# A change to a kernel

A Trainium2 kernel in Tile. Each change is traced through the code before it is run; then its result is given, and at the end why.

## The inputs

The reference program's inputs, by name, type and shape:

~~~text
L0_attn_a_x: float32 [4, 1024, 128]
L0_attn_a_w_in: float32 [128, 128]
L0_attn_a_w_x: float32 [128, 96]
L0_attn_a_w_dt: float32 [64, 128]
L0_attn_a_b_dt: float32 [128]
L0_attn_a_A_log: float32 [128, 16]
L0_attn_a_Dp: float32 [128]
L0_attn_b_w_in: float32 [128, 384]
L0_attn_b_b_in: float32 [384]
L0_attn_b_w_conv: float32 [384, 1, 3]
L0_attn_b_b_conv: float32 [384]
L0_attn_b_w1: float32 [3, 64]
L0_attn_b_b1: float32 [64]
L0_attn_b_w2: float32 [64, 64]
L0_attn_b_b2: float32 [64]
L0_attn_b_w3: float32 [64, 128]
L0_attn_b_filt_bias: float32 [128]
L0_attn_b_w_out: float32 [128, 128]
L0_attn_b_b_out: float32 [128]
L0_ffn_Wr: float32 [128, 8]
L0_ffn_br: float32 [8]
L0_ffn_W1: float32 [8, 128, 128]
L0_ffn_b1: float32 [8, 128]
L0_ffn_W2: float32 [8, 128, 128]
L0_ffn_b2: float32 [8, 128]
~~~

## The kernel

This version passes the check below. Parts that the changes do not touch are left out, as marked.

~~~python
from contextlib import ExitStack
import concourse.bass as bass
import concourse.tile as tile
from concourse import mybir
from concourse.masks import make_identity
from concourse._compat import with_exitstack
F32 = mybir.dt.float32
BF16 = mybir.dt.bfloat16
I32 = mybir.dt.int32
AF = mybir.ActivationFunctionType
ALU = mybir.AluOpType
AX = mybir.AxisListType
PSUM = bass.MemoryType.PSUM
DRAM = bass.MemoryType.DRAM
P = 128
EPS = 1e-5
DT_MIN = 0.001
DT_MAX = 0.1
QUADS = 4
NOWHERE = 1 << 16
BIG = 2.0 ** 100
MISC = 4
SPINS = False
RANKS = {
    "carries": 14.5625, "clear": 18.3125, "decays": -4.25, "decays_sent": -8.5, "expert": -0.4375,
    "fetch": 1.75, "filters": 12.875, "for_hyena": 10.5, "for_routes": -2.875, "head_stats": -2.875,
    "hyena": 0.5625, "hyena_norm": -1.125, "products": -5.5, "route": -4.4375, "scans": -0.1875,
    "ssm_head": -6.5625, "sums": -0.625, "vectors": -2.6875, "weights": -2.9375, "head_stats0": -3,
    "head_stats1": 3.875, "head_stats2": -2.375, "head_stats3": -0.5, "ssm_head0": -6.6875, "ssm_head1": 2,
    "ssm_head2": 4.375, "ssm_head3": 13.4375, "decays_sent0": -4.8125, "decays_sent1": -9.75,
    "decays_sent2": -8.5625, "decays_sent3": -1.5, "decays_sent4": -8.5, "decays0": 1.875, "decays1": 4.3125,
    "decays2": 13.125, "decays3": 15.9375, "decays4": 10.75, "scans0": -4, "scans1": -0.3125,
    "scans2": 0.4375, "scans3": 1, "scans4": 1.1875, "carries0": 11.75, "carries1": 14, "carries2": 14.6875,
    "carries3": 11.5625, "carries4": 14.3125, "products0": 12.125, "products1": -5.3125, "products2": -5.6875,
    "products3": -5.625, "products4": 15.375, "sums0": 3.125, "sums1": 8.75, "sums2": 13.6875,
    "sums3": 0.6875, "sums4": 2.1875, "clear0": 15.1875, "route00": 10.4375, "route01": 13.1875,
    "route02": -4.4375, "route03": 3.25, "route04": 4.125, "expert00": 3.375, "expert01": 2.75,
    "expert02": 0.5625, "expert03": 3.5625, "expert04": -0.5, "expert05": 0.25, "expert06": 3.375,
    "expert07": -0.4375, "clear1": 17.875, "route10": -0.0625, "route11": 1.0625, "route12": 4, "route13": 4,
    "route14": 22.625, "expert10": 23.375, "expert11": 4.8125, "expert12": 22.875, "expert13": 23.125,
    "expert14": 5.0625, "expert15": 5.1875, "expert16": 5.125, "expert17": 23.1875, "fetch0": -0.75,
    "fetch1": 1.8125, "fetch2": 4.5, "hyena_norm0": 4.125, "hyena00": -14.5, "hyena01": -15.5625,
    "hyena_norm1": -0.625, "hyena10": -0.125, "hyena11": -21.5, "hyena_norm2": -0.9375, "hyena20": 1.125,
    "hyena21": 0.5625, "hyena_norm3": 3.5, "hyena30": 4.1875, "hyena_norm4": 5.75, "hyena41": 4.5625,
}
ALL_EXPERTS = ((3, 4), (4,))
TAPS_ON_VECTOR = (0,)
FB_ON_VECTOR = True
RESIDUAL_ON_VECTOR = (3, 4)
B_OUT_ON_POOL = True
RINGS = {'hid': 5, 'xeT': 3, 'eo': 4, 'xe': 3}
ON_VECTOR = 10
class Mark:
    def __init__(self):
        self.at = self.on = None
class Buf:
    def __init__(self, ring, turn, t):
        self.ring, self.turn, self.t = ring, turn, t
    def back(self, at):
        self.ring.back[self.turn] = at
class Ring:
    def __init__(self, n, make):
        self.make, self.back = make, [0.0] * n
    def next_free(self, n):
        times = sorted(t for t in self.back if t is not None)
        return times[n - 1] if len(times) >= n else None
    def take(self):
        turn = min((t, i) for i, t in enumerate(self.back) if t is not None)[1]
        self.back[turn] = None
        return Buf(self, turn, self.make(turn))
class Op:
    def __init__(self, on, time, after=None, take=(), free=(), lag=0.0, mark=None):
        self.on, self.time, self.after = on, time, after
        self.take, self.free, self.lag, self.mark = take, free, lag, mark
class Weave:
    def __init__(self):
        self.until = {}
        self.parts = []
        self.said = []
    def add(self, rank, gen, name=""):
        part = [rank, gen, None, None, name]
        self.parts.append(part)
        self.move(part, None)
    def move(self, part, value):
        try:
            part[2] = part[1].send(value)
        except StopIteration:
            self.parts.remove(part)
    def begin(self, part):
        op = part[2]
        at = max(self.until.get(u, 0.0) for u in op.on)
        for m in [part[3]] if op.after is None else op.after:
            m = m or part[3]
            if m is None:
                continue
            if m.at is None:
                return None
            at = max(at, m.at + (0.0 if m.on == op.on[0] else 0.15))
        for ring in set(op.take):
            t = ring.next_free(op.take.count(ring))
            if t is None:
                return None
            at = max(at, t)
        return at
    def choose(self):
        found = [(part, at) for part in self.parts if (at := self.begin(part)) is not None]
        assert found, "no part can go on"
        part, at = min(found, key=lambda f: f[1] + f[0][0])
        while True:
            fits = [
                f for f in found
                if f[0] is not part and not f[0][2].take and set(f[0][2].on) & set(part[2].on) - {"X"}
                and f[1] < at and f[1] + f[0][2].time <= at
            ]
            if not fits:
                return part, at
            part, at = min(fits, key=lambda f: f[1] + f[0][0])
    def run(self):
        while self.parts:
            part, at = self.choose()
            op = part[2]
            for u in op.on:
                if u != "X":
                    self.until[u] = at + op.time
            m = op.mark or Mark()
            m.at, m.on = at + op.time + op.lag, op.on[0]
            for b in op.free:
                (b() if callable(b) else b).back(m.at)
            self.said.append((at, op.on, op.time, part[4]))
            part[3] = m
            self.move(part, (m, [ring.take() for ring in op.take]))
@with_exitstack
def kernel_body(
    ctx: ExitStack,
    tc: tile.TileContext,
    x: bass.AP,
    a_w_in: bass.AP,
    a_w_x: bass.AP,
    a_w_dt: bass.AP,
    a_b_dt: bass.AP,
    a_A_log: bass.AP,
    a_Dp: bass.AP,
    b_w_in: bass.AP,
    b_b_in: bass.AP,
    b_w_conv: bass.AP,
    b_b_conv: bass.AP,
    b_w1: bass.AP,
    b_b1: bass.AP,
    b_w2: bass.AP,
    b_b2: bass.AP,
    b_w3: bass.AP,
    b_filt_bias: bass.AP,
    b_w_out: bass.AP,
    b_b_out: bass.AP,
    f_Wr: bass.AP,
    f_br: bass.AP,
    f_W1: bass.AP,
    f_b1: bass.AP,
    f_W2: bass.AP,
    f_b2: bass.AP,
    out: bass.AP,
):
    nc = tc.nc
    V, S, G, T, SP = nc.vector, nc.scalar, nc.gpsimd, nc.tensor, nc.sync
    NB, SEQ, D = x.shape
    NT = SEQ // P
    HALF = 512
    NH = SEQ // HALF
    TPH = HALF // P
    NS = a_A_log.shape[1]
    CG = P // NS
    NG = D // CG
    IG = NG // QUADS
    R = a_w_dt.shape[0]
    E = f_Wr.shape[1]
    CAP = NB * SEQ // E
    TPE = CAP // P
    FW = b_w2.shape[0]
    DT_SPAN = DT_MAX - DT_MIN
    STREAMS = (0, 2)
    LAST = NB - 1
    GATE, HOME, KEEP = D, D + 1, D + 2
    ROW = (D, D + 2 + D)
    UNITS = [(b, tuple(range(NH))) for b in range(LAST)] + [(LAST, (h,)) for h in range(NH)]
    assert D == P and NS * CG == P and NH == 2
    ctx.enter_context(tc.manual_schedule(engines={e.engine for e in (V, S, T, SP)}))
    const = ctx.enter_context(tc.tile_pool(name="const", bufs=1))
    work = ctx.enter_context(tc.tile_pool(name="work", bufs=1))
    small = ctx.enter_context(tc.tile_pool(name="small", bufs=4))
    dram = ctx.enter_context(tc.tile_pool(name="dram", bufs=1, space=DRAM))
    pmisc = ctx.enter_context(tc.tile_pool(name="pmisc", bufs=1, space=PSUM))
    pinp = ctx.enter_context(tc.tile_pool(name="pinp", bufs=1, space=PSUM))
    pacc = ctx.enter_context(tc.tile_pool(name="pacc", bufs=1, space=PSUM))
    if SPINS:
        pspin = ctx.enter_context(tc.tile_pool(name="pspin", bufs=1, space=PSUM))
    def ring(name, shape, n, pool=work, dtype=F32):
        n = RINGS.get(name, n)
        return Ring(n, lambda i: pool.tile(shape, dtype, tag=f"{name}{i}", name=f"{name}{i}", bufs=1))
    misc = ring("misc", [P, HALF], MISC, pmisc)
    acc = ring("acc", [P, HALF], 2, pacc)
    inps = ring("inp", [P, NH, HALF], 1, pinp)
    wide = [P, SEQ]
    bars = ring("bar", wide, 5)
    hss = xe1s = ring("hs", [P, TPE * ROW[1]], 6)
    xTss = gots = ring("xTs", wide, 3)
    heads_r = hyenas_r = ring("head", [P, SEQ + 2], 4)
    Css = ring("Cs", wide, 2)
    yts = ring("yt", wide, 1)
    xns = ring("xn", [P, NT, D], 1)
    rTs = ring("rT", wide, 1)
    rows_1 = ring("row1", [P, NT, ROW[1]], 2)
    rows_sps = ring("rows_sp", [D, SEQ], 2, dram)
    rows_r = ring("row", wide, 2)
    xes = ring("xe", [P, TPE, D], 3)
    xeTs = ring("xeT", [P, CAP], 2)
    hids = sqs = ring("hid", [P, CAP], 3)
    eos = ring("eo", [P, TPE, D], 2)
    m01s = ring("m01", [3 * E, HALF], 2, dtype=BF16)
    losses = ring("loss", [E, HALF], 2, dtype=BF16)
    weave = Weave()
    part = weave.add
    S.preload_act_table_set("natural_log_exp_and_others")
    landed = {}
    loading = [1.5]
    def arrives(name, size):
        loading[0] += max(0.15, size / 250.0)
        m = Mark()
        m.at, m.on = loading[0] + 1.6, "Q"
        landed[name] = m
    x_sb = const.tile([P, NB, NT, D], F32, name="x_sb")
    def load_x(b, h):
        ts = slice(h * TPH, (h + 1) * TPH)
        SP.dma_start(out=x_sb[:, b, ts], in_=x[b].rearrange("(t p) d -> p t d", p=P)[:, ts])
        arrives(("x", b, h), 256)
    for h in range(NH):
        load_x(0, h)
    def load(shape, src, name):
        t = const.tile(shape, F32, name=name)
        SP.dma_start(out=t, in_=src)
        size = 4
        for n in shape:
            size *= n
        arrives(name, size / 1024.0)
        return t
    w_in = load([D, D], a_w_in, "w_in")
    w_x = load([D, R + 2 * NS], a_w_x, "w_x")
    w_dt = load([R, D], a_w_dt, "w_dt")
    A_dn = load([D, NS], a_A_log, "A_dn")
    Dp_bc = load([D, D], a_Dp.partition_broadcast(D), "Dp_bc")
    row_srcs = [
        ("b_dt", a_b_dt, 1),
        ("b_out", b_b_out, 1),
        ("b_in", b_b_in, b_b_in.shape[0] // P),
        ("b_conv", b_b_conv, b_b_conv.shape[0] // P),
        ("filt_bias", b_filt_bias, 1),
        ("b1", f_b1, E),
    ]
    NROW = sum(n for _, _, n in row_srcs)
    rows = const.tile([NROW, P], F32, name="rows")
    at, r0 = {}, 0
    for name, src, n in row_srcs:
        flat = src.rearrange("a b -> (a b)") if len(src.shape) == 2 else src
        S.dma_start(out=rows[r0 : r0 + n, :], in_=flat.rearrange("(n p) -> n p", p=P))
        at[name] = r0
        r0 += n
    landed["rows"] = Mark()
    landed["rows"].at, landed["rows"].on = 7.0, "Q"
    for b in range(1, NB):
        for h in range(NH):
# ... lines 270 to 282 left out
    hw_in = hw_b.t[:, 0 : b_w_in.shape[1]]
    SP.dma_start(out=hw_in, in_=b_w_in)
    arrives("hw_in", 192)
    W1 = load([D, E, D], f_W1.rearrange("e d f -> d e f"), "W1")
    W2 = load([D, E, D], f_W2.rearrange("e f d -> f e d"), "W2")
    weave.until["Q"] = loading[0]
    pool_last = {"firm": None, "loose": []}
    def behind(i, loose=False):
        def edge(to):
            tc.add_manual_dep(
                i.ins, to.ins.name,
                mybir.DependencyInfo(mybir.DependencyClass.NoSync, mybir.DependencyReason.DATA), reason="order",
            )
        if pool_last["firm"] is not None:
            edge(pool_last["firm"])
        if loose:
# ... lines 299 to 304 left out
    ident = const.tile([P, P], F32, name="ident")
    make_identity(nc, ident)
    one_col = const.tile([P, 1], F32, name="one_col")
    G.memset(one_col, 1.0)
    ones_bf = const.tile([P, HALF], BF16, name="ones_bf")
    G.memset(ones_bf, 1.0)
    sel = const.tile([P, IG, P // QUADS], F32, name="sel")
    G.memset(sel, 0.0)
    round_ = const.tile([P, P], F32, name="round")
    G.tensor_copy(round_[:, 0 : P // 2], ident[:, P // 2 :])
    G.tensor_copy(round_[:, P // 2 :], ident[:, 0 : P // 2])
    tri = const.tile([P, P], BF16, name="tri")
    G.memset(tri, 1.0)
    G.affine_select(tri, tri, pattern=[[1, P]], compare_op=ALU.is_ge, fill=0.0, base=0, channel_multiplier=-1)
    first_i = const.tile([P, E], I32, name="first_i")
    G.iota(first_i, pattern=[[-1, E]], base=E, channel_multiplier=0)
    queue_i = const.tile([P, E], I32, name="queue_i")
    G.iota(queue_i, pattern=[[CAP, E]], base=-NOWHERE, channel_multiplier=0)
    zeros_bf = const.tile([P, (NT + 1) * E], BF16, name="zeros_bf")
    G.memset(zeros_bf, 0.0)
    zeros = const.tile([P, D], F32, name="zeros")
    G.memset(zeros, 0.0)
    home = const.tile([P, NB * NT], I32, name="home")
    G.iota(home, pattern=[[P, NB * NT]], base=0, channel_multiplier=1)
    empty = const.tile([P, 1, ROW[1]], F32, name="empty")
    G.memset(empty, 0.0)
    nowhere = const.tile([P, 1], I32, name="nowhere")
    G.iota(nowhere, pattern=[[0, 1]], base=NOWHERE, channel_multiplier=0)
    G.tensor_copy(empty[:, :, HOME].bitcast(I32), nowhere)
    mean_f = const.tile([P, P], F32, name="mean_f")
    G.memset(mean_f, 1.0 / D)
    own = const.tile([E, E], BF16, name="own")
    G.memset(own, 1.0)
    G.affine_select(own, own, pattern=[[1, E]], compare_op=ALU.is_equal, fill=0.0, base=0, channel_multiplier=-1)
    of_c = const.tile([P, CG], F32, name="of_c")
    V.tensor_reduce(of_c, ident.rearrange("p (g c) -> p c g", c=CG), AX.X, ALU.add)
    of_g = const.tile([P, NG], F32, name="of_g")
# ... lines 342 to 344 left out
    first = const.tile([P, E], F32, name="first")
    V.tensor_copy(first, first_i)
    queue = const.tile([P, E], F32, name="queue")
    V.tensor_copy(queue, queue_i)
    pool_last["firm"] = None
    weave.until["V"] = weave.until["G"] = 3.0
    cols = const.tile([P, NROW], F32, name="cols")
    def col(name, i=0):
        return cols[:, at[name] + i : at[name] + i + 1]
    ready = {k: Mark() for k in ("cols", "wz", "A_rep", "A_pair", "wB", "wC", "wD", "route", "hyena", "toep", "b2_3")}
    def in_three(name, out, src, n):
        rest, part32 = (small.tile([E, P], F32, name=k, bufs=1)[0:n, :] for k in ("rest", "part32"))
        behind(G.tensor_copy(rest, src))
        for k in range(3):
            behind(G.tensor_copy(out[:, k, :], rest))
            if k < 2:
                behind(G.tensor_copy(part32, out[:, k, :]))
                behind(G.tensor_tensor(rest, rest, part32, ALU.subtract))
    less_b = const.tile([D, 1], F32, name="less_b")
    b_u = const.tile([D, 1], F32, name="b_u")
    of_gb = const.tile([D, NG], F32, name="of_gb")
    b_out_bc = const.tile([P, D], F32, name="b_out_bc")
    b_out_r = const.tile([1, 3, P], BF16, name="b_out_r")
    b2_3 = const.tile([E, 3, D], BF16, name="b2_3")
    b2_k = const.tile([3, E, D], BF16, name="b2_k")
    b2_ke = const.tile([3 * E, D], BF16, name="b2_ke")
    A_rep = const.tile([D, NS, CG], F32, name="A_rep")
    A_pair = const.tile([P, NG], F32, name="A_pair")
    A_min = const.tile([P, NG], F32, name="A_min")
    wz = const.tile([D, P], F32, name="wz")
    wB = const.tile([D, P], F32, name="wB")
    wC = const.tile([D, P], F32, name="wC")
    wD = const.tile([D, D], F32, name="wD")
    wD_round = const.tile([D, D], F32, name="wD_round")
    def weights():
        _, (s,) = yield Op("T", 0.0, after=[], take=[rows_r])
        A_own, wB_rep, wC_rep = (s.t[:, k * P : (k + 1) * P].rearrange("d (n c) -> d n c", c=CG) for k in range(3))
        w_inT, lowT = s.t[:, 3 * P : 4 * P], s.t[0:R, 4 * P : 5 * P]
        _, (p,) = yield Op("T", 0.3, after=[landed["w_in"]], take=[misc])
# ... lines 384 to 386 left out
        _, (p,) = yield Op("T", 0.3, after=[None, landed["w_x"]], take=[misc])
# ... lines 388 to 390 left out
        _, (p,) = yield Op("T", 0.4, after=[None, landed["w_dt"]], take=[misc])
# ... lines 392 to 400 left out
        _, (p,) = yield Op("T", 0.45, take=[misc], after=[None, ready["cols"]])
# ... lines 402 to 418 left out
    def vectors():
        _, (p,) = yield Op("T", 0.3, after=[landed["rows"]], take=[misc])
        T.transpose(p.t[:, :NROW], rows, ident[:NROW, :NROW])
        yield Op("V", 0.4, free=[p], mark=ready["cols"])
        V.tensor_copy(cols, p.t[:, :NROW])
        V.tensor_scalar_mul(less_b, col("b_dt"), -1.0)
        V.tensor_scalar_add(b_u, col("b_dt"), DT_MIN / DT_SPAN)
        V.tensor_scalar_mul(of_gb, of_g, b_u)
    Wr_c = const.tile([P, E + 1], F32, name="Wr_c")
    centre = const.tile([P, P], F32, name="centre")
    b_str = const.tile([P, 3, 2], F32, name="b_str")
    b_edge = const.tile([P, 2, 2], F32, name="b_edge")
    hw_k = const.tile([D, 2 - len(TAPS_ON_VECTOR), 3, D], F32, name="hw_k")
    hw_keep = const.tile([D, max(1, len(TAPS_ON_VECTOR)), D], F32, name="hw_keep")
    fb_diag = None if FB_ON_VECTOR else const.tile([P, P], F32, name="fb_diag")
    place_of = {j: k for js in (TAPS_ON_VECTOR, [j for j in range(2) if j not in TAPS_ON_VECTOR]) for k, j in enumerate(js)}
    toep = const.tile([P, 2 * P], F32, name="toep")
    def for_routes():
        _, (p,) = yield Op("T", 0.3, after=[landed["Wr"]], take=[misc])
# ... lines 438 to 446 left out
        for k in range(3):
            SP.dma_start(out=b2_ke[k * E : (k + 1) * E, :], in_=b2_3[:, k, :])
            SP.dma_start(out=b2_k[k : k + 1].rearrange("k e d -> k (e d)"), in_=b2_3[:, k, :])
    def for_hyena():
        yield Op("Q", 0.3, after=[landed["W2"]], lag=2.0)
        if B_OUT_ON_POOL:
            SP.dma_start(out=b_out_bc, in_=b_b_out.partition_broadcast(P))
        else:
            b_out0 = small.tile([1, P], F32, name="b_out0", bufs=1)
            SP.dma_start(out=b_out0, in_=b_b_out.rearrange("(n p) -> n p", p=P))
            yield Op("GL", 2.0)
            in_three("b_out", b_out_r, b_out0, 1)
        yield Op("V", 1.4, after=[ready["cols"], landed["w_conv"]])
        for j, s in enumerate(STREAMS):
            first_tap = b_str[:, 0, j : j + 1]
            V.scalar_tensor_tensor(b_edge[:, j, 0:1], col("b_in", s), w_conv[:, s, 2:3], col("b_conv", s), ALU.mult, ALU.add)
            V.scalar_tensor_tensor(b_edge[:, j, 1:2], col("b_in", s), w_conv[:, s, 1:2], b_edge[:, j, 0:1], ALU.mult, ALU.add)
            V.scalar_tensor_tensor(first_tap, col("b_in", s), w_conv[:, s, 0:1], b_edge[:, j, 1:2], ALU.mult, ALU.add)
        if not FB_ON_VECTOR:
            yield Op("G", 0.3)
            behind(G.tensor_scalar_mul(fb_diag, ident, col("filt_bias")))
        for j, s in enumerate(STREAMS):
            if j in TAPS_ON_VECTOR:
                yield Op("G", 0.4, after=[None, landed["hw_in"]], mark=ready["hyena"] if j == 1 else None)
# ... lines 471 to 486 left out
    def filters():
        def silu(name, z_ps, bias):
            yield Op("V", 0.2)
            z = small.tile([FW, 1], F32, name=f"z{name}", bufs=1)
            V.tensor_tensor(z, z_ps.t[:FW, 0:1], bias, ALU.add)
            yield Op("A", 0.2, free=[z_ps])
            e = small.tile([FW, 1], F32, name=f"e{name}", bufs=1)
# ... lines 494 to 497 left out
            h = small.tile([FW, 1], F32, name=f"h{name}", bufs=1)
            V.tensor_tensor(h, z, e, ALU.mult)
            return h
        _, (s,) = yield Op("V", 0.5, take=[rows_r])
        padded, h2_bc, decay = s.t[:, 0 : 3 * P], s.t[0:FW, 3 * P : 4 * P], s.t[:, 4 * P : 5 * P]
        pos = small.tile([3, 1], F32, name="pos", bufs=1)
        V.memset(pos, 0.0)
        V.memset(padded, 0.0)
        _, (p,) = yield Op("T", 0.2, after=[None, landed["fb_bc"]], take=[misc])
        T.matmul(p.t[:FW, 0:1], w1, pos, start=True, stop=True)
        h1 = yield from silu("1", p, fb1)
        _, (p,) = yield Op("T", 0.2, take=[misc])
        T.matmul(p.t[:FW, 0:1], w2, h1, start=True, stop=True)
        h2 = yield from silu("2", p, fb2)
        yield Op("V", 0.3)
        V.tensor_copy(h2_bc, h2.to_broadcast([FW, P]))
        yield Op("A", 0.6)
        S.activation(decay, fb_bc, AF.Abs)
        S.activation(decay, decay, AF.Exp, scale=-0.0)
        _, (p,) = yield Op("T", 0.4, take=[misc])
        T.matmul(p.t[:, :D], h2_bc, w3, start=True, stop=True)
        yield Op("V", 0.3, free=[p])
        V.tensor_tensor(padded[:, P : 2 * P], p.t[:, :D], decay, ALU.mult)
        yield Op("Q", 0.8, lag=2.0, free=[s])
        skew = dram.tile([P, 3 * P], F32, name="skew")
        SP.dma_start(out=skew, in_=padded)
        yield Op("Q", 0.6, lag=2.0, mark=ready["toep"])
        SP.dma_start(
            out=toep,
            in_=bass.AP(skew.tensor, skew.offset + P, [[3 * P - 1, P], [1, 2 * P]]),
        )
    def halves():
        return [Mark() for _ in range(NH)]
    x_at = [[[landed["x", b, h] for h in range(NH)]] + [halves() for _ in range(3)] for b in range(NB)]
    chosen = [const.tile([P, NB, NT, E], BF16, name=f"mask{i}") for i in range(2)]
    slots = const.tile([P, NB, NT], I32, name="slot")
    gates = const.tile([P, NB, NT], F32, name="gate")
    masked = [[Mark() for _ in UNITS] for _ in range(2)]
    sent = [dram.tile([E * CAP, ROW[i]], F32, name=f"sent{i}") for i in range(2)]
    made = dram.tile([E * CAP + 1, D], F32, name="made")
    cleared = [[Mark() for _ in range(4)] for _ in range(2)]
    joined = [[Mark() for u in range(len(UNITS)) if u not in ALL_EXPERTS[i]] for i in range(2)]
    stored = [Mark() for _ in range(E)]
    join_of = [dict(zip([u for u in range(len(UNITS)) if u not in ALL_EXPERTS[i]], joined[i])) for i in range(2)]
    kept_out = {(b, h): Mark() for u, (b, hs) in enumerate(UNITS) for h in hs if u not in ALL_EXPERTS[1]}
    had = [[const.tile([P, E], F32, name=f"had{i}{u}") for u in range(len(UNITS))] for i in range(2)]
    counted = [[Mark() for _ in UNITS] for _ in range(2)]
    def clear(layer):
        n = ROW[layer]
        flat = sent[layer].rearrange("(p k) d -> p k d", p=P)
        src = empty[:, 0] if layer else zeros
        k_n = flat.shape[1] // 4
        for k in range(4):
            yield Op("Q", 2.2 + 2.2 * layer, after=[landed["W2"]], lag=2.0, mark=cleared[layer][k])
            SP.dma_start(
                out=flat[:, k * k_n : (k + 1) * k_n],
                in_=src.unsqueeze(1).to_broadcast([P, k_n, n]),
            )
            if k == 0 and layer == 0:
                SP.dma_start(out=made[E * CAP : E * CAP + 1, :], in_=zeros[0:1, 0:D])
    def tiles(hs):
        return range(hs[0] * TPH, (hs[-1] + 1) * TPH)
    COPIES = {"head": NB, "h8": LAST, "h4": NH, "r8": LAST, "r4": NH}
    def x_tile(b):
        return lambda t: x_sb[:, b, t, :]
    def stats(who, x_of, hs, after, mark=None):
        ts = tiles(hs)
        n, t0 = len(ts), ts[0]
        mv = small.tile([P, n, V.BN_AGGR_DIM], F32, name=f"mv_{who}", bufs=COPIES[who])
        for h in hs:
            yield Op("V", 1.15, after=[after[h]])
            st = small.tile([P, TPH, V.BN_STATS_DIM], F32, name="st", bufs=1)
            for i, t in enumerate(tiles((h,))):
                V.bn_stats(st[:, i, :], x_of(t))
            for i, t in enumerate(tiles((h,))):
                V.bn_aggr(mv[:, t - t0, :], st[:, i, :])
        return (yield from deviations(who, n, mv[:, :, 1], mv[:, :, 0], "VL", mark))
    def deviations(who, n, var, mean, on, mark=None):
        yield Op(on, 0.2)
        v = small.tile([P, n], F32, name=f"v_{who}", bufs=COPIES[who])
        V.tensor_scalar_add(v, var, EPS)
        yield Op("A", 0.4)
        r = small.tile([P, n], F32, name=f"r_{who}", bufs=COPIES[who])
        S.activation(r, v, AF.Ln)
        S.activation(r, r, AF.Exp, scale=-0.5)
        m, _ = yield Op("VL", 0.95, mark=mark)
        q = small.tile([P, n], F32, name=f"q{n}", bufs=1)
        V.tensor_tensor(q, r, r, ALU.mult)
        V.tensor_tensor(q, q, v, ALU.mult)
        V.tensor_scalar(q, q, -0.5, 1.5, ALU.mult, ALU.add)
        V.tensor_tensor(r, r, q, ALU.mult)
        shift = small.tile([P, n], F32, name=f"shift_{who}", bufs=COPIES[who])
        V.scalar_tensor_tensor(shift, mean, -1.0, r, ALU.mult, ALU.mult)
        return r, shift, m
    def apply(out, x_of, hs, r, shift, after, on="A", marks=None):
        marks = marks or {h: Mark() for h in hs}
        t0 = hs[0] * TPH
        for h in hs:
            yield Op("VL" if on == "V" else "A", TPH * (0.25 if on == "V" else 0.4), after=after, mark=marks[h])
            for t in tiles((h,)):
                i = t - t0
                if on == "V":
                    V.tensor_scalar(out[:, i, :], x_of(t), r[:, i : i + 1], shift[:, i : i + 1], ALU.mult, ALU.add)
                else:
                    S.activation(out[:, i, 0:D], x_of(t), AF.Identity, scale=r[:, i : i + 1], bias=shift[:, i : i + 1])
        return marks
    def flip(dst, src_of, hs, after, on="A", free=(), to=0):
        marks = {}
        for h in hs:
            _, (p,) = yield Op("T", 0.52, after=[after[h]], take=[misc], free=free if h == hs[-1] else ())
            for k in range(TPH):
                T.transpose(p.t[:, k * P : (k + 1) * P], src_of(h * TPH + k), ident)
            marks[h], _ = yield Op(on, 0.57 if on == "A" else 0.65, free=[p])
            (S.copy if on == "A" else V.tensor_copy)(dst[:, to + h * HALF : to + (h + 1) * HALF], p.t)
        return marks
    def half(h):
        return slice(h * HALF, (h + 1) * HALF)
    def marks(n):
        return [Mark() for _ in range(n)]
    heads = [dict(rows=Mark(), u=Mark(), B=Mark(), C=Mark(), xT=Mark(), norm=Mark()) for _ in range(NB)]
    spans = [dict(bar_in=marks(NG), bars=marks(NG), hs=marks(NG), prods=marks(NG), bar_b={}, hs_b={}) for _ in UNITS]
    carry = const.tile([P, NG], F32, name="carry")
    carried = marks(NG)
    order = [(i, q) for i in range(IG) for q in range(QUADS)]
    def head_stats(b):
        H = heads[b]
        H["r"], H["shift"], _ = yield from stats("head", x_tile(b), tuple(range(NH)), x_at[b][0], H["norm"])
    def ssm_head(b):
        H = heads[b]
        both = range(NH)
        quick = "V" if b == 0 else "A"
        _, (xn, xT) = yield Op(quick, 0.0, after=[H["norm"]], take=[xns, xTss])
# ... lines 630 to 632 left out
        _, (mag, sp) = yield Op("A", 0.0, take=[heads_r, heads_r])
# ... lines 634 to 648 left out
        stored_sp, (rw,) = yield Op("Q", 2.2, take=[rows_sps], lag=2.0, mark=H["rows"])
        SP.dma_start(out=rw.t, in_=sp.t[:, 0:SEQ])
        H["rows_b"] = rw
        _, (du,) = yield Op("V", 0.0, take=[heads_r], after=[])
# ... lines 653 to 667 left out
    def width(hs):
        return len(hs) * HALF
    def decays_sent(u):
        (b, hs), U = UNITS[u], spans[u]
        H = heads[b]
        for k, (i, q) in enumerate(order):
            g = q * IG + i
            m, (bar,) = yield Op("Q", 1.1 * len(hs), after=[H["rows"]], take=[bars], lag=2.0, mark=U["bar_in"][k])
            rw = H["rows_b"].t
            SP.dma_start(
                out=bar.t[:, : width(hs)],
                in_=bass.AP(rw.tensor, rw.offset + g * CG * SEQ + hs[0] * HALF, [[0, NS], [SEQ, CG], [1, width(hs)]]),
            )
            U["bar_b"][k] = bar
            if k == NG - 1 and hs[-1] == NH - 1:
                yield Op("X", 0.0, free=[H["rows_b"]])
    def decays(u):
        (b, hs), U = UNITS[u], spans[u]
        for k, (i, q) in enumerate(order):
            g = q * IG + i
            yield Op("A", 0.28 + 0.48 * len(hs), after=[U["bar_in"][k], ready["A_pair"]], mark=U["bars"][k])
            bar = U["bar_b"][k].t[:, : width(hs)]
            S.activation(bar, bar, AF.Exp, scale=A_pair[:, g : g + 1], bias=A_min[:, g : g + 1])
    def scans(u):
        (b, hs), U = UNITS[u], spans[u]
        H = heads[b]
        before = [H["B"], H["u"], ready["A_rep"]]
        _, (inp,) = yield Op("V", 0.0, take=[inps], after=before)
        for i, h in enumerate(hs):
            last = h == NH - 1
            _, (p,) = yield Op("T", 0.9, after=before, take=[misc], free=[H["du_b"]] if last else [])
# ... lines 699 to 702 left out
        for k in range(NG):
# ... lines 704 to 711 left out
            U["hs_b"][k] = hst
            if u == len(UNITS) - 1 and k >= NG - ON_VECTOR:
                yield Op("VL", 0.69, after=[None, H["C"]], free=[H["C_b"]] if k == NG - 1 else [], mark=U["prods"][k])
                V.tensor_tensor(hst.t[:, :w], hst.t[:, :w], H["C_b"].t[:, hs[0] * HALF : hs[0] * HALF + w], ALU.mult)
    def carries(u):
        (b, hs), U = UNITS[u], spans[u]
        if hs[-1] < NH - 1:
            for k in range(NG):
                yield Op("A", 0.2, after=[U["hs"][k]], mark=carried[k])
                S.copy(carry[:, k : k + 1], U["hs_b"][k].t[:, width(hs) - 1 : width(hs)])
    def products(u):
        (b, hs), U = UNITS[u], spans[u]
        H = heads[b]
        n = NG - ON_VECTOR if u == len(UNITS) - 1 else NG
        w, c0 = width(hs), hs[0] * HALF
        for k in range(n):
            goes_on = hs[-1] < NH - 1
            yield Op("GL", 0.14 + 1.09 * len(hs), after=[U["hs"][k], H["C"]] + ([carried[k]] if goes_on else []),
                     free=[H["C_b"]] if k == NG - 1 and not goes_on else [], mark=U["prods"][k])
            hst = U["hs_b"][k].t[:, :w]
            behind(G.tensor_tensor(hst, hst, H["C_b"].t[:, c0 : c0 + w], ALU.mult))
    def sums(u):
        (b, hs), U = UNITS[u], spans[u]
        H = heads[b]
        yield Op("T", 0.0, after=[H["xT"], ready["wD"]])
        _, ys = yield Op("T", 0.9 * len(hs), take=[acc] * len(hs), free=[H["xT_b"]] if hs[-1] == NH - 1 else [])
        ys = dict(zip(hs, ys))
        for h in hs:
            T.matmul(ys[h].t, wD_round if h else wD, H["xT_b"].t[:, half(h)], start=True, stop=False, skip_group_check=True)
        n = 2 if len(hs) == 2 else 4
        for k in range(0, NG, n):
            yield Op("T", 1.0, after=U["prods"][k : k + n], free=[lambda j=j: U["hs_b"][j] for j in range(k, k + n)])
            for h in hs:
                for j in range(k, k + n):
                    i, q = order[j]
                    c = slice((q + 2 * h) % QUADS * 32, (q + 2 * h) % QUADS * 32 + 32)
                    T.matmul(
                        ys[h].t[c, :], sel[:, i, :], U["hs_b"][j].t[:, half(h - hs[0])],
                        start=False, stop=(i == IG - 1), skip_group_check=True, tile_position=(0, c.start),
                    )
        _, (yt,) = yield Op("A", 0.0, take=[yts])
# ... lines 753 to 756 left out
        for h in hs:
            on_v = u in RESIDUAL_ON_VECTOR
            _, (p,) = yield Op("T", 0.9 if on_v else 1.78, after=[outs[h]], take=[misc], free=[yt] if h == hs[-1] else [])
            xs = x_sb[:, b, h * TPH : (h + 1) * TPH, :].rearrange("p t d -> p (t d)")
            if not on_v:
                T.matmul(p.t, ident, xs, start=True, stop=False, skip_group_check=True)
            for k in range(TPH):
                t = h * TPH + k
                T.matmul(p.t[:, k * P : (k + 1) * P], yt.t[:, t * P : (t + 1) * P], round_ if h else ident,
                         start=on_v, stop=True, skip_group_check=True)
            if on_v:
                yield Op("V", 0.69, free=[p], mark=x_at[b][1][h])
# ... lines 769 to 772 left out
    def per_token(a):
        return a.unsqueeze(2).to_broadcast([P, a.shape[1], E])
    def per_expert(a, n):
        return a.unsqueeze(1).to_broadcast([P, n, E])
    def route(layer, u):
# ... lines 778 to 783 left out
        alone = u in ALL_EXPERTS[layer]
        if layer and not alone:
            yield Op("T", 0.0, after=[x_at[b][3][hs[0]]])
            row = shared["row", u]
# ... lines 788 to 790 left out
        _, (rT,) = yield Op("T", 0.0, take=[rTs], after=[xm[hs[0]]])
# ... lines 792 to 799 left out
        _, (p,) = yield Op("T", 0.215 * n, after=list(turned.values()) + [ready["route"]], take=[misc], free=[rT])
        ps = p.t
        for i, t in enumerate(ts):
            T.matmul(ps[:, i * E1 : (i + 1) * E1], rT.t[:, t * P : (t + 1) * P], Wr_c, start=True, stop=True, skip_group_check=True)
        for i, h in enumerate(hs):
            _, _ = yield Op("T", 0.215 * TPH, after=[None, squares[h]], free=[sq_b[h]])
            for k in range(TPH):
                T.matmul(ps[:, n * E1 + i * TPH + k : n * E1 + i * TPH + k + 1], sq_b[h].t[:, k * P : (k + 1) * P], mean_f[:, 0:1],
                         start=True, stop=True, skip_group_check=True)
        logits = ps[:, : n * E1].rearrange("p (t e) -> p t e", e=E1)
        r, shift, _ = yield from deviations(who, n, ps[:, n * E1 : n * E1 + n], logits[:, :, E], "V")
        yield Op("VL", 0.95, free=[p])
        lg = small.tile([P, n, E], F32, name=f"lg_{who}", bufs=COPIES[who])
        V.tensor_tensor(lg, logits[:, :, 0:E], per_token(r), ALU.mult)
        V.tensor_tensor(lg, lg, per_expert(br_bc, n), ALU.add)
        mx = small.tile([P, n], F32, name=f"mx_{who}", bufs=COPIES[who])
        V.tensor_reduce(mx, lg, AX.X, ALU.max)
        V.tensor_tensor(lg, lg, per_token(mx), ALU.subtract)
        m_ex, _ = yield Op("A", 0.25)
        ex = small.tile([P, n, E], F32, name=f"ex_{who}", bufs=COPIES[who])
# ... lines 820 to 825 left out
        _, (p,) = yield Op("T", 0.07 * (n + 1), take=[misc])
        ps = p.t
        T.matmul(ps[:, : (n + 1) * E], tri, zeros_bf[:, : (n + 1) * E], start=True, stop=False, skip_group_check=True)
        T.matmul(ps[:, : n * E], tri, mask.rearrange("p t e -> p (t e)"), start=False, stop=False, skip_group_check=True)
        for i in range(n):
            T.matmul(
                ps[:, (i + 1) * E : (n + 1) * E], ones_bf[:, 0:P], mask[:, i : i + 1, :].to_broadcast([P, n - i, E]),
                start=False, stop=(i == n - 1), skip_group_check=True,
            )
        m_p, _ = yield Op("V", 0.45, after=[None] + ([counted[layer][u - 1]] if u else []), free=[p], mark=counted[layer][u])
        place = small.tile([P, n + 1, E], F32, name=f"place_{who}", bufs=COPIES[who])
# ... lines 837 to 844 left out
        gate = small.tile([P, n], F32, name=f"gate_{who}", bufs=COPIES[who])
        V.tensor_reduce(gate, ex, AX.X, ALU.add)
        V.reciprocal(gate, gate)
        m_gk, _ = yield Op("VL", 0.9, after=[None, m_p])
# ... lines 849 to 862 left out
        m_to, _ = yield Op("VL", 1.0)
# ... lines 864 to 866 left out
        slot_f = small.tile([P, n], F32, name=f"slot_f_{who}", bufs=1)
        V.tensor_reduce(slot_f, at_q, AX.X, ALU.add)
        to = small.tile([P, n], I32, name=f"to_{who}", bufs=COPIES[who])
        V.tensor_scalar_add(to, slot_f, float(NOWHERE))
        if layer == 0:
            V.tensor_scalar(slot, slot_f, float(NOWHERE), float(E * CAP), ALU.add, ALU.min)
            _, (row,) = yield Op("A", 0.0, take=[rows_r], after=[m_gk])
            row.t = row.t[:, 0:SEQ].rearrange("p (t d) -> p t d", d=D)
        else:
            V.tensor_copy(row.t[:, 0:n, GATE], gk)
        done = yield from apply(row.t, x_of, hs, r, shift, [m_gk])
        for i, t in enumerate(ts):
            last = i == n - 1
            m, _ = yield Op("G", 1.27, after=[done[t // TPH], m_to] + cleared[layer], lag=2.5 + 0.5 * layer,
                            free=[row] if last else [], mark=join_of[layer][u] if last else None)
            send = G.indirect_dma_start(
                out=sent[layer], out_offset=bass.IndirectOffsetOnAxis(ap=to[:, i : i + 1], axis=0),
                in_=row.t[:, i, :], in_offset=None, bounds_check=E * CAP - 1, oob_is_err=False,
            )
            tc.declare_no_dep(send.ins, group=f"send{layer}", reason="no two tokens have one place")
            tc.add_to_no_dep_group(f"send{layer}", send.ins)
            behind(send, loose=True)
    def expert(layer, e):
        n = ROW[layer]
        _, (xe,) = yield Op("Q", 1.1 * n / D, after=joined[layer], take=[xe1s if layer else xes], lag=2.2)
        if layer:
            xe.t = xe.t.rearrange("p (k d) -> p k d", k=TPE)
        SP.dma_start(out=xe.t, in_=sent[layer][e * CAP : (e + 1) * CAP, :].rearrange("(p k) d -> p k d", k=TPE))
        _, (p, xeT) = yield Op("T", 0.5, take=[misc, xeTs], free=[] if layer else [xe])
        for k in range(TPE):
# ... lines 897 to 899 left out
        _, (p, hid) = yield Op("T", 0.9, after=[None, landed["W1"]], take=[misc, hids], free=[xeT])
# ... lines 901 to 903 left out
        _, (p, eo) = yield Op("T", 1.4, after=[None, landed["W2"], ready["b2_3"]], take=[misc, eos], free=[hid])
        T.matmul(
            p.t.rearrange("p (k d) -> p k d", d=D), ones_bf[0:3, 0:P], b2_k[:, e : e + 1, :].to_broadcast([3, TPE, D]),
            start=True, stop=False, skip_group_check=True,
        )
        for k in range(TPE):
            T.matmul(p.t[:, k * D : (k + 1) * D], hid.t[:, k * P : (k + 1) * P], W2[:, e, :], start=False, stop=True, skip_group_check=True)
        made_e = p.t.rearrange("p (k d) -> p k d", d=D)
        if layer == 0:
            yield Op("A", 0.58, free=[p])
            S.copy(eo.t, made_e)
            yield Op("Q", 1.1, free=[eo], lag=2.2, mark=stored[e])
            SP.dma_start(out=made[e * CAP : (e + 1) * CAP, :].rearrange("(p k) d -> p k d", k=TPE), in_=eo.t)
            return
        yield Op("V", 1.1, free=[p])
# ... lines 919 to 922 left out
        for k in range(TPE):
            yield Op("G", 1.27, after=[None] + list(kept_out.values()), lag=2.5, free=[xe, eo] if k == TPE - 1 else [])
            send = G.indirect_dma_start(
                out=out.rearrange("b s d -> (b s) d"),
                out_offset=bass.IndirectOffsetOnAxis(ap=xe.t[:, k, HOME : HOME + 1].bitcast(I32), axis=0),
                in_=eo.t[:, k, :], in_offset=None, bounds_check=NB * SEQ - 1, oob_is_err=False,
            )
            tc.declare_no_dep(send.ins, group="home", reason="no token has two places")
            tc.add_to_no_dep_group("home", send.ins)
            behind(send, loose=True)
    def fetch(u):
        b, hs = UNITS[u]
        _, (got,) = yield Op("G", 0.0, after=stored, take=[gots])
        got.t = got.t.rearrange("p (t d) -> p t d", d=D)
        ms = []
        for t in tiles(hs):
# ... lines 939 to 943 left out
            ms.append(m)
        for i, h in enumerate(hs):
            yield Op("V", 1.1, after=[ms[(i + 1) * TPH - 1]], free=[got] if h == hs[-1] else [], mark=x_at[b][2][h])
            for t in range(h * TPH, (h + 1) * TPH):
                V.scalar_tensor_tensor(
                    x_sb[:, b, t], got.t[:, t, :], gates[:, b, t : t + 1], x_sb[:, b, t], ALU.mult, ALU.add)
    def dense(layer, b, h, row, rowed, kept, m_kept, gk, free):
        t0 = h * TPH
        kept3 = small.tile([P, TPH, 3, E], F32, name="kept3", bufs=2)
        yield Op("A", 0.25, after=[m_kept])
        S.copy(kept3, kept.unsqueeze(2).to_broadcast([P, TPH, 3, E]))
        _, (p, m01, loss) = yield Op("T", 0.52, take=[misc, m01s, losses])
        for k in range(TPH):
            T.transpose(p.t[: 3 * E, k * P : (k + 1) * P], kept3[:, k].rearrange("p k e -> p (k e)"), ident)
        lost, _ = yield Op("V", 0.65)
        V.tensor_scalar(loss.t, p.t[:E, :], -1.0, BIG, ALU.add, ALU.mult)
        m_01, _ = yield Op("V", 0.62, free=[p])
        V.tensor_copy(m01.t, p.t[: 3 * E, :])
        _, (xT,) = yield Op("T", 0.0, take=[rTs], after=[])
        turned = yield from flip(xT.t, lambda t: row[:, t - t0, :], (h,), rowed, free=free)
        _, (o,) = yield Op("T", 0.0, take=[acc], after=[x_at[b][1 + 2 * layer][h]])
        def hidden(e):
            last = e == E - 1
            _, (p, hid) = yield Op("T", 1.3, after=[turned[h], lost, landed["W1"], ready["cols"]], take=[misc, hids],
                                   free=[xT, loss] if last else [])
            T.matmul(p.t, W1[:, e, :], xT.t[:, half(h)], start=True, stop=False)
            T.matmul(p.t, own[:, e : e + 1].to_broadcast([E, P]), loss.t, start=False, stop=True)
            m, _ = yield Op("A", 0.7, free=[p])
            S.activation(hid.t, p.t, AF.Relu, bias=col("b1", e))
            return m, hid
        def onward(e, m, hid):
            yield Op("T", 0.93, after=[m, landed["W2"]], free=[hid])
            T.matmul(o.t, W2[:, e, :], hid.t, start=(e == 0), stop=False, skip_group_check=True)
        waiting = []
        for e in range(E):
# ... lines 979 to 984 left out
        _, (oT,) = yield Op("A", 0.0, take=[xeTs], after=[])
        yield Op("T", 0.42, after=[m_01, ready["b2_3"]], free=[m01])
        T.matmul(o.t, b2_ke, m01.t, start=False, stop=True, skip_group_check=True)
        yield Op("A", 0.58, free=[o])
        S.copy(oT.t, o.t)
        _, (p,) = yield Op("T", 0.5, take=[misc], free=[oT])
# ... lines 991 to 996 left out
        if layer:
            yield Op("Q", 1.1)
            SP.dma_start(out=out[b].rearrange("(t p) d -> p t d", p=P)[:, t0 : t0 + TPH], in_=x_sb[:, b, t0 : t0 + TPH])
    shared = {}
    row_at = marks(len(UNITS))
    normed = [halves() for _ in range(NB)]
    tail_of = const.tile([P, NB, P + 2], F32, name="tail_of")
    tails = [halves() for _ in range(NB)]
    u_tail = const.tile([P, NB, 2, 2], F32, name="u_tail")
    def hyena_norm(u):
        b, hs = UNITS[u]
        r, shift, _ = yield from stats(f"h{len(tiles(hs))}", x_tile(b), hs, x_at[b][2])
        _, (xn,) = yield Op("A", 0.0, take=[xns])
        shared["xn", u] = xn
        yield from apply(xn.t, x_tile(b), hs, r, shift, None, marks={h: normed[b][h] for h in hs})
    def taps(b, h, j, xT, turned, out):
        s = STREAMS[j]
        _, (p,) = yield Op("T", 0.88, after=[turned, ready["hyena"]], take=[misc])
# ... lines 1015 to 1020 left out
        m, _ = yield Op("V", 2.1 if h else 1.65, free=[p])
# ... lines 1022 to 1029 left out
    def hyena(u, h):
# ... lines 1031 to 1034 left out
        _, (b0, b1) = yield Op("G", 0.1, after=[normed[b][h]] + ([tails[b][0]] if h else []), take=[hyenas_r, hyenas_r])
# ... lines 1036 to 1070 left out
        flat = yield from flip(vT, lambda t: s2[:, t * P - h * HALF : (t + 1) * P - h * HALF], (h,), {h: m}, to=-h * HALF)
        if not last:
            yield Op("G", 0.4, after=[flat[h]], mark=tails[b][0])
            behind(G.tensor_copy(tail_of[:, b, 0:P], vT[:, HALF - P : HALF]))
            behind(G.tensor_copy(tail_of[:, b, P : P + 2], xT[:, HALF : HALF + 2]))
        _, (p,) = yield Op("T", 1.8 if FB_ON_VECTOR else 2.7, after=[flat[h], ready["toep"]], take=[misc])
        if not FB_ON_VECTOR:
            T.matmul(p.t, fb_diag, s2, start=True, stop=False, skip_group_check=True)
        for k in range(TPH):
            o = p.t[:, k * P : (k + 1) * P]
            T.matmul(o, vT[:, k * P : (k + 1) * P], toep[:, 0:P], start=FB_ON_VECTOR, stop=(h + k == 0), skip_group_check=True)
            if h + k:
                from_ = vT[:, (k - 1) * P : k * P] if k else tail_of[:, b, 0:P]
                T.matmul(o, from_, toep[:, P : 2 * P], start=False, stop=True, skip_group_check=True)
        yield Op("V", 1.45 if FB_ON_VECTOR else 0.69, free=[p])
        if FB_ON_VECTOR:
# ... lines 1087 to 1091 left out
        _, (p,) = yield Op("T", 0.9 if B_OUT_ON_POOL else 1.8, take=[misc], free=[b0, b1])
        if not B_OUT_ON_POOL:
            for i in range(3):
                T.matmul(
                    p.t.rearrange("p (r n) -> p r n", n=P), ones_bf[0:1, 0:P], b_out_r[:, i : i + 1, :].to_broadcast([1, TPH, P]),
                    start=(i == 0), stop=False, skip_group_check=True,
                )
        for k in range(TPH):
            T.matmul(p.t[:, k * P : (k + 1) * P], s2[:, k * P : (k + 1) * P], w_out, start=B_OUT_ON_POOL, stop=True, skip_group_check=True)
        if u in ALL_EXPERTS[1]:
            yield Op("V", 0.69, free=[p], mark=x_at[b][3][h])
            V.tensor_tensor(xs, p.t.rearrange("p (t d) -> p t d", d=D), xs, ALU.add)
            return
        if h == hs[0]:
            yield Op("V", 0.0, after=[None] + ([row_at[u - 1]] if u and u - 1 not in ALL_EXPERTS[1] else []))
            _, (row,) = yield Op("V", 0.2, take=[rows_1], mark=row_at[u])
            shared["row", u] = row
# ... lines 1109 to 1113 left out
        i = h * TPH - t0
        kept_x = row.t[:, i : i + TPH, KEEP : KEEP + D]
        V.tensor_tensor(kept_x, p.t.rearrange("p (t d) -> p t d", d=D), xs, ALU.add)
        yield Op("Q", 1.1, lag=2.0, mark=kept_out[b, h])
        SP.dma_start(out=out[b].rearrange("(t p) d -> p t d", p=P)[:, h * TPH : (h + 1) * TPH], in_=kept_x)
    def behind_last(piece, i, ended):
        if i:
            yield Op("X", 0.0, after=[ended[i - 1]])
        yield from piece(i)
        yield Op("X", 0.0, mark=ended[i])
    def rank(name):
        return RANKS[name] if name in RANKS else RANKS[name.rstrip("0123456789")]
    def go(piece, *of):
        name = piece.__name__ + "".join(str(o) for o in of)
        part(rank(name), piece(*of), name)
    go(weights)
    go(vectors)
    go(for_routes)
    for b in range(NB):
        go(head_stats, b)
    for piece, n in ((ssm_head, NB),) + tuple((p, len(UNITS)) for p in (decays_sent, decays, scans, carries, products, sums)):
        ended = marks(n)
        for i in range(n):
            name = f"{piece.__name__}{i}"
            part(rank(name), behind_last(piece, i, ended), name)
    go(filters)
    go(for_hyena)
    for layer in range(2):
        go(clear, layer)
        for u in range(len(UNITS)):
            go(route, layer, u)
        for e in range(E):
            go(expert, layer, e)
    for u in range(len(UNITS)):
        if u not in ALL_EXPERTS[0]:
            go(fetch, u)
    for u, (b, hs) in enumerate(UNITS):
        go(hyena_norm, u)
        for h in hs:
            go(hyena, u, h)
    weave.run()
_INS = [
    'L0_attn_a_x', 'L0_attn_a_w_in', 'L0_attn_a_w_x', 'L0_attn_a_w_dt', 'L0_attn_a_b_dt', 'L0_attn_a_A_log',
    'L0_attn_a_Dp', 'L0_attn_b_w_in', 'L0_attn_b_b_in', 'L0_attn_b_w_conv', 'L0_attn_b_b_conv', 'L0_attn_b_w1',
    'L0_attn_b_b1', 'L0_attn_b_w2', 'L0_attn_b_b2', 'L0_attn_b_w3', 'L0_attn_b_filt_bias', 'L0_attn_b_w_out',
    'L0_attn_b_b_out', 'L0_ffn_Wr', 'L0_ffn_br', 'L0_ffn_W1', 'L0_ffn_b1', 'L0_ffn_W2', 'L0_ffn_b2',
]
_OUTS = [((4, 1024, 128), 'float32')]
def kernel(**inputs):
    import numpy as _np
    import concourse.bacc as _bacc
    import concourse.tile as _tile
    from concourse import mybir as _mybir
    from concourse.bass_utils import run_bass_kernel_spmd as _run
    nc = _bacc.Bacc("TRN2", target_bir_lowering=False, num_devices=1)
    arrays, args = {}, []
    for name in _INS:
        a = _np.ascontiguousarray(inputs[name])
        arrays[f"in_{name}_dram"] = a
        args.append(nc.dram_tensor(f"in_{name}_dram", a.shape, _mybir.dt.from_np(a.dtype), kind="ExternalInput").ap())
    for i, (shape, dtype) in enumerate(_OUTS):
        dt = _mybir.dt.from_np(_np.dtype(dtype))
        args.append(nc.dram_tensor(f"out_{i}_dram", shape, dt, kind="ExternalOutput").ap())
    with _tile.TileContext(nc) as tc:
        kernel_body(tc, *args)
    r = _run(nc, [arrays], core_ids=[0])
    got = tuple(r.results[0][f"out_{i}_dram"] for i in range(len(_OUTS)))
    return got[0]
~~~

## The check

Each version is built for the chip and then run in the instruction-level simulator with its race detector on. The run must end, and the outputs must be finite and agree with the reference within bounds. A version can fail by a data race, a semaphore race, a deadlock, NaN or inf, wrong values, a read of memory that it has not written, or a refusal by the build. The simulator fills memory that was never written with NaN and refuses most reads of bytes that still belong to an earlier tile. Tile gives a tile its slot at its first write; tiles of one tag take their slots in the order in which the code first writes them, while other ready work may be reordered; a deadlock over slots is found when the kernel is built.

## Change 1, to the kernel above

~~~diff
--- before.py
+++ after.py
@@ -549,7 +549,7 @@
         k_n = flat.shape[1] // 4
         for k in range(4):
             yield Op("Q", 2.2 + 2.2 * layer, after=[landed["W2"]], lag=2.0, mark=cleared[layer][k])
-            SP.dma_start(
+            if layer: SP.dma_start(
                 out=flat[:, k * k_n : (k + 1) * k_n],
                 in_=src.unsqueeze(1).to_broadcast([P, k_n, n]),
             )
~~~

### Trace

1. The diff has one hunk, in `clear`. The broadcast DMA into `flat[:, k * k_n : (k + 1) * k_n]` now issues only when `layer` is 1. It touches the DRAM tile `sent[0]`, the source `zeros`, the marks `cleared[0][k]` and the SP queue. No tile, pool, PSUM bank or shape is added.

2. Sizes. `_OUTS` gives NB = 4, SEQ = 1024, D = 128. `misc` tiles are `[P, HALF]`, and `expert` writes TPE blocks of D columns into `p.t` and views the whole tile as `p (k d)` against a `[3, TPE, D]` operand, so TPE = 4 and CAP = 512. Then E = 4096 / 512 = 8, matching the ranks `expert00` to `expert07`. `sent[0]` is `[4096, 128]` fp32. `flat` is `[128, 32, 128]` and `k_n` = 8.

3. The loop for layer 0. Before the change, trip k = 0 zeroed rows p·32 + 0..7 for each p, k = 1 rows p·32 + 8..15, k = 2 rows p·32 + 16..23, and k = 3 rows p·32 + 24..31: all 4096 rows. Now none of the four trips writes `sent[0]`. The `if layer:` covers only the one call. `if k == 0 and layer == 0` stands at the same indent, so row 4096 of `made` is still zeroed from `zeros[0:1, 0:D]`. Layer 1 still clears `sent[1]` from `empty`.

4. Do the weave's waits survive? The `yield Op("Q", ..., mark=cleared[layer][k])` line is kept, so each mark gets its time and the sends' `after=[...] + cleared[layer]` is met. The times are unchanged, so the emitted order is the old one less four DMAs, and no ring waits differently.

5. Which waits go with the removed DMAs? The write-after-write edges from the clears to the sends into `sent[0]`, and the edges from the clears to the loads in `expert`. Sends have no earlier write left to overtake. The loads still depend on the sends: `declare_no_dep` groups only the sends among themselves, "no two tokens have one place". On SP, the neighbouring `made` DMA writes another tile. No race follows from the removal.

6. Who writes `sent[0]` now? Only `G.indirect_dma_start(out=sent[layer], ...)`, one row per token at index `to`, with `bounds_check=E * CAP - 1, oob_is_err=False`. It runs over the tiles `ts` of a unit.

7. How many rows can those sends fill? `UNITS` is (0, both halves), (1, both), (2, both), (3, half 0), (3, half 1). `ALL_EXPERTS[0]` is (3, 4), and `join_of[0]` holds only u = 0, 1, 2. For u = 3 or 4 the last trip's `join_of[layer][u]` would have no key, so in code that builds those units do not complete the send loop; `fetch` likewise runs only for u = 0, 1, 2. Units 0 to 2 carry 3 × 1024 = 3072 tokens. At most 3072 of 4096 rows are written, so at least 1024 stay unwritten whatever the routing.

8. Who reads them? `expert(0, e)` loads `sent[layer][e * CAP : (e + 1) * CAP, :]` whole: e = 0 rows 0..511, e = 4 rows 2048..2559, e = 7 rows 3584..4095. The eight loads cover every row, so at least two experts' worth of unwritten rows reach `xe.t`. The simulator fills such memory with NaN.

9. Is this load refused, or does it carry NaN? One refusal concerns bytes that still belong to an earlier tile. `sent[0]` has its own name in the `dram` pool, and no printed line shares its slot. The bytes are merely unwritten, so the load copies NaN into the `xe` ring tile.

10. Where does the NaN go? The lines after `for k in range(TPE):` in `expert`, and those of `route` and `fetch`, are left out. The printed lines show the chain `xe` to `xeT` to `hid` by their `free` lists. In `T.matmul(p.t[:, k * D : (k + 1) * D], hid.t[:, k * P : (k + 1) * P], W2[:, e, :], ...)` each column of `hid` gives one output partition, and the contraction runs over features. NaN therefore stays in empty places, passes `S.copy(eo.t, made_e)` and lands in `made`.

11. Does it reach `out`? `slot` is clamped by `ALU.min` with `E * CAP`: a placed token points at its own row, a dropped one at the zero row 4096. On the printed lines no token points at an empty place, so the final values could remain right. The NaN is still an operand of compute instructions on PE, whose PSUM results ACT then reads.

12. Weighing. Steps 4 and 5 exclude a deadlock and a race, and no operand changes for the build. Steps 7 and 8 give a read of unwritten DRAM on every schedule and for every input. It should first show as NaN on the way, in `xe` and the expert's PSUM tiles. A report of the load itself as an unwritten read ranks second. A pass remains possible if only the outputs are tested, since step 11 finds no path to `out`. The forecast is NaN met in the layer-0 experts.

Verdict before the run: it produces NaN or inf (chance of passing: 33 in 100).

### Result

The version produced NaN or inf.

~~~text
NonfiniteError: sent0_209 has 128 nan elements, 0.1953125%
~~~

## Why change 1 failed

Another version passed the same check. Against the failing version:

~~~diff
--- before.py
+++ after.py
@@ -20,7 +20,7 @@
 NOWHERE = 1 << 16
 BIG = 2.0 ** 100
 MISC = 4
-SPINS = False
+FILLED = 0.75
 RANKS = {
     "carries": 14.5625, "clear": 18.3125, "decays": -4.25, "decays_sent": -8.5, "expert": -0.4375,
     "fetch": 1.75, "filters": 12.875, "for_hyena": 10.5, "for_routes": -2.875, "head_stats": -2.875,
@@ -77,6 +77,7 @@
         self.until = {}
         self.parts = []
         self.said = []
+        self.fill = None
     def add(self, rank, gen, name=""):
         part = [rank, gen, None, None, name]
         self.parts.append(part)
@@ -119,6 +120,8 @@
         while self.parts:
             part, at = self.choose()
             op = part[2]
+            if self.fill and op.on == "T" and op.time > 0:
+                self.fill(at)
             for u in op.on:
                 if u != "X":
                     self.until[u] = at + op.time
@@ -191,8 +194,6 @@
     pmisc = ctx.enter_context(tc.tile_pool(name="pmisc", bufs=1, space=PSUM))
     pinp = ctx.enter_context(tc.tile_pool(name="pinp", bufs=1, space=PSUM))
     pacc = ctx.enter_context(tc.tile_pool(name="pacc", bufs=1, space=PSUM))
-    if SPINS:
-        pspin = ctx.enter_context(tc.tile_pool(name="pspin", bufs=1, space=PSUM))
     def ring(name, shape, n, pool=work, dtype=F32):
         n = RINGS.get(name, n)
         return Ring(n, lambda i: pool.tile(shape, dtype, tag=f"{name}{i}", name=f"{name}{i}", bufs=1))
@@ -219,6 +220,13 @@
     losses = ring("loss", [E, HALF], 2, dtype=BF16)
     weave = Weave()
     part = weave.add
+    def fill(at):
+        idle = at - weave.until.get("T", 0.0) - 0.3
+        free = [(t, i) for i, t in enumerate(misc.back) if t is not None and t <= weave.until.get("T", 0.0)]
+        if idle > 0 and free:
+            p = misc.make(min(free)[1])
+            for _ in range(int(FILLED * idle / 0.216)):
+                T.matmul(p, ones_bf[:, 0:P], ones_bf, start=True, stop=True, skip_group_check=True)
     S.preload_act_table_set("natural_log_exp_and_others")
     landed = {}
     loading = [1.5]
@@ -549,7 +557,7 @@
         k_n = flat.shape[1] // 4
         for k in range(4):
             yield Op("Q", 2.2 + 2.2 * layer, after=[landed["W2"]], lag=2.0, mark=cleared[layer][k])
-            if layer: SP.dma_start(
+            SP.dma_start(
                 out=flat[:, k * k_n : (k + 1) * k_n],
                 in_=src.unsqueeze(1).to_broadcast([P, k_n, n]),
             )
@@ -1151,6 +1159,7 @@
         go(hyena_norm, u)
         for h in hs:
             go(hyena, u, h)
+    weave.fill = fill
     weave.run()
 _INS = [
     'L0_attn_a_x', 'L0_attn_a_w_in', 'L0_attn_a_w_x', 'L0_attn_a_w_dt', 'L0_attn_a_b_dt', 'L0_attn_a_A_log',
~~~

The message names `sent0`, the DRAM tile `sent[0]`, with 128 NaN elements at 0.1953125%, so the access spans 65536 elements. That is 512 × 128, one expert's share, and 128 elements equal one row: likely the load `SP.dma_start(out=xe.t, in_=sent[layer][e * CAP : (e + 1) * CAP, :]...)`, with one place empty. The message does not say which expert.

With `if layer:` before the clearing DMA, nothing zeroes `sent[0]`. Its remaining writer, `G.indirect_dma_start(out=sent[layer], ...)`, fills one row per placed token, while `expert` loads all `CAP` rows. The deciding rule comes from the check and the message: unwritten DRAM holds NaN, and an fp32 load that reads it ends the run. In the kernel above, the four broadcasts from `zeros` covered all 4096 rows first, which protected this same load.

The hunk in `clear` drops `if layer:` and restores those broadcasts. The other hunks remove `SPINS` and add filler matmuls from `ones_bf` into free `misc` tiles; they do not touch `sent[0]`, and the kernel above passes without them. That is a cure: every loaded row is then written.

On a chip the empty rows would hold stale HBM bytes. The printed matmul into `p.t[:, k * D : (k + 1) * D]` keeps a place in its own output partition, and `slot` is clamped to the zero row `E * CAP`. The gather in `fetch` is left out, so harm to `out` is unsettled; not run.

The trace in hindsight. Steps 7 and 8 decided it: at most 3072 of 4096 rows are sent, and the loads cover every row. Step 12's "should first show as NaN on the way, in `xe` and the expert's PSUM tiles" is off: the message names `sent0`, 128 of 65536 elements, likely at the load, before any compute. The result settles the kind of report that step 9 asked about: NaN, not an unwritten read. The run does not show step 9's last clause, that the load copies NaN into the `xe` tile, nor step 8's rows reaching `xe.t`: the message names the source, `sent0`. It counts 128 elements in one access and does not test step 7's total of 1024 rows. It also removes the pass that step 12 left open, since the run stops on NaN outside `out`. Step 7 inferred the exit for units 3 and 4 from a missing key; steps 10 and 11 rested on left-out lines of `expert`, `route` and `fetch`, and remain untested.

To carry over. When a clear of a scatter's destination is removed, count the rows that the scatter can fill against the rows that later loads read whole. Any shortfall is a load of unwritten memory, even if no output uses those rows.
